# A change to a kernel

A Trainium2 kernel in raw Bass. Each change is traced through the code before it is run; then its result is given, and at the end why.

## The inputs

From the reference program:

~~~python
kernel_name = 'mk_metaformer_d1_conv_nhwc256_r2_977fab'
~~~

The reference program's inputs, by name, type and shape:

~~~text
x: float32 [4, 32, 32, 128]
L0_conv_w_offset: float32 [3, 3, 128, 27]
L0_conv_b_offset: float32 [27]
L0_conv_filt: float32 [128, 128, 3, 3]
L0_ffn_gate_w: float32 [128, 8]
L0_ffn_gate_b: float32 [8]
L0_ffn_W1: float32 [8, 128, 256]
L0_ffn_b1: float32 [8, 256]
L0_ffn_W2: float32 [8, 256, 128]
L0_ffn_b2: float32 [8, 128]
~~~

## The kernel

This version passes the check below. Parts that the changes do not touch are left out, as marked.

~~~python
from contextlib import ExitStack
import concourse.bass as bass
from concourse import mybir
F32 = mybir.dt.float32
BF16 = mybir.dt.bfloat16
I32 = mybir.dt.int32
U32 = mybir.dt.uint32
ALU = mybir.AluOpType
ACT = mybir.ActivationFunctionType
AX_X = mybir.AxisListType.X
P = 128
IMAGES, SIDE = 4, 32
C = 128
TAPS = 9
OFFS = 3 * TAPS
TILE = 4
TILES = SIDE // TILE
BANDS = IMAGES * SIDE // TILE
BPI = BANDS // IMAGES
REACH = 2
HALO = REACH + 1
WIN = TILE + 2 * HALO
Q = WIN * WIN
PADDED = SIDE + 2 * HALO
BORDER_ROWS = PADDED - 1
PITCH = SIDE + HALO
# ... lines 27 to 33 stand in the diff
PARTS = 3
SLOT = PARTS * HATS
# ... lines 36 to 39 left out
EXPERTS, HID = 8, 256
HALVES = HID // P
BLOCK = 256
SUBS = BLOCK // P
IDLE = P * BANDS + BLOCK
# ... lines 45 to 59 stand in the diff
T_BLKROW = T_BLK + BLOCKS
# ... lines 61 to 65 left out
SLOW_LINKS = 55
def window_constants():
# ... lines 68 to 74 left out
    rel = np.zeros((P, TAPS, 2, WIN), np.float32)
# ... lines 76 to 79 left out
    spread = np.zeros((2, PARTS, 2, WIN, 2, 2, Q), np.float32)
    q = np.arange(Q)
    for odd in range(2):
        for part in range(PARTS):
            spread[odd, part, 0, q % WIN, odd, 0, q] = 1
            spread[odd, part, 1, q // WIN, odd, 1, q] = 1
    spread = spread.reshape(2 * SLOT, 4 * Q)
    fold = np.zeros((4, 32, OFFS), np.float32)
    fold[:, np.arange(OFFS), np.arange(OFFS)] = 1
    base = np.zeros((BANDS, P, 2 * TAPS + 2), np.float32)
# ... lines 90 to 93 left out
    e = np.arange(EXPERTS)
# ... lines 95 to 104 stand in the diff
        "fold": fold.reshape(P, OFFS),
        "base": base,
        "ident": np.eye(P, dtype=np.float32),
        "before": np.triu(np.ones((P, P), np.float32), 1),
# ... lines 109 to 117 stand in the diff
        def sem(name):
            return ctx.enter_context(nc.semaphore(name))
# ... lines 120 to 126 stand in the diff
        fold_sb = sb("fold_sb", [P, OFFS])
        ident_sb = sb("ident_sb", [P, P])
        identb_sb = sb("identb_sb", [P, P], BF16)
        before_f = sb("before_f", [P, P])
# ... lines 131 to 137 stand in the diff
        filt_sb = sb("filt_sb", [C, TAPS, C])
        gw_sb = sb("gw_sb", [C, EXPERTS])
        gb_sb = sb("gb_sb", [P, EXPERTS])
        w_all = sb("w_all", [P, EXPERTS, WROW])
        eps_c = sb("eps_c", [P, 1])
        eps_t = sb("eps_t", [P, 1])
        ones = sb("ones", [P, 1])
        warm = sb("warm", [P, 1])
        zero = sb("zero", [ZERO_ROWS, 2 * HALO * C])
        wide = sb("wide", [P, 4 * TAPS * C])
        x_nat = wide[:, 0:BANDS * C].rearrange("p (b c) -> p b c", c=C)
        x1 = sb("x1", [P, BANDS, C])
# ... lines 150 to 156 stand in the diff
        rs8 = sb("rs8", [P, BANDS])
# ... lines 158 to 168 left out
        S = sb("S", [Q, 2, TAPS * P])
        xwin = sb("xwin", [Q, 2, TILES, C])
        samp = sb("samp", [C, 2, TAPS, P])
        st1 = sb("st1", [P, 2, 6])
# ... lines 173 to 178 stand in the diff
        pos = sb("pos", [P, 2 * TAPS])
        posi = sb("posi", [P, 2 * TAPS], I32)
        posf = sb("posf", [P, 2 * TAPS])
        over = sb("over", [P, 2 * TAPS])
# ... lines 183 to 192 left out
        top = sb("top", [P, 2, EXPERTS])
# ... lines 194 to 197 left out
        place = sb("place", [P, EXPERTS])
        placed = sb("placed", [P, 2, EXPERTS])
# ... lines 200 to 208 stand in the diff
        tri_t = sb("tri_t", [1, EXPERTS, EXPERTS])
        upto = sb("upto", [1, EXPERTS])
        past = sb("past", [1, BLOCKS, EXPERTS])
# ... lines 212 to 228 stand in the diff
        for name in (
# ... lines 230 to 232 left out
            "offs_ready mask_ready near_ready near_psum far_ready dve_stat8 dve_hat dve_stat dve_rstd dve_slow "
# ... lines 234 to 245 stand in the diff
        block = ctx.enter_context(nc.Block())
# ... lines 247 to 259 left out
        def settle(eng):
            eng.sem_inc(s.settled, 1)
        def block_at(turn, place):
            return turn * RING + place, place % RING, turn + place // RING
        TURNS = BLOCKS // RING
        REST = BLOCKS - TURNS * RING
        def block_loop(eng, step):
            for place in range(RING):
                step(0, place)
            with eng.Fori(1, TURNS) as turn:
                for place in range(RING):
                    step(turn, place)
            for place in range(REST):
                step(TURNS, place)
        def previous(turn, place):
            return (turn - 1, RING - 1) if place == 0 else (turn, place - 1)
        def is_first(turn, place):
            return isinstance(turn, int) and turn * RING + place == 0
        def is_last(turn, place):
            return isinstance(turn, int) and turn * RING + place == BLOCKS - 1
# ... lines 280 to 287 stand in the diff
# ... lines 288 to 296 left out
        def at_least(eng, semaphore, value):
            if not isinstance(value, int) or value > 0:
                eng.wait_ge(semaphore, value)
        @block.sync
        def _(sp):
# ... lines 302 to 332 left out
            def pad_image():
# ... lines 334 to 345 left out
                for m in range(IMAGES):
                    cells = xpad[m, HALO:HALO + SIDE, HALO:HALO + SIDE, :].rearrange("(b r) (t d) c -> r d t b c",
                                                                                     r=TILE, d=TILE)
                    for r in range(TILE):
                        for d in range(TILE):
                            first = SIDE * r + TILES * d
# ... lines 352 to 357 stand in the diff
            store_lines(0, half, half, s.xn_stored_first)
            store_lines(1, 0, BPI, s.xn_stored_rest)
            sp.wait_ge(s.gap_written, 16 * (IMAGES + 1))
# ... lines 361 to 363 left out
            store_lines(2, 0, BPI, s.xn_stored_rest)
# ... lines 365 to 372 stand in the diff
            flag = is_far(sp)
            with sp.If(flag):
                pad_image()
# ... lines 376 to 402 stand in the diff
                             ).then_inc(rows_arrived[slot], 16)
            def load_blocks(turn, places):
                rows = list(first_rows(turn, places[0], 1))
                for at, place in enumerate(places):
                    if at + 1 == len(rows) and not is_last(turn, place):
                        rows += first_rows(turn, place + 1, min(2, len(places) - at))
                    load_weights(turn, place, rows[at])
# ... lines 410 to 416 stand in the diff
            sp.wait_ge(s.scat_even, 32 * (BANDS // 2))
            sp.wait_ge(s.scat_odd, 32 * (BANDS // 2))
            sp.wait_ge(s.pads_written, 16 * EXPERTS)
# ... lines 420 to 423 left out
            with sp.Fori(0, TURNS // 2) as i:
# ... lines 425 to 445 stand in the diff
            nc.gpsimd.memset(woff_sb[:, :, :], 0.0).then_inc(s.zeroed, 1)
            nc.gpsimd.memset(eps_c[:, :], LN_C_EPS).then_inc(s.zeroed, 1)
            nc.gpsimd.memset(ones[:, :], 1.0).then_inc(s.zeroed, 1)
            nc.gpsimd.memset(xnT[:, :, :, :], 0.0).then_inc(s.zeroed, 1)
            nc.gpsimd.memset(eps_t[:, :], LN_T_EPS).then_inc(s.zeroed, 1)
            nc.gpsimd.memset(mask[:, :, :, :], 1.0).then_inc(s.zeroed, 1)
# ... lines 452 to 457 stand in the diff
# ... lines 458 to 474 left out
            def pack(b, par):
# ... lines 476 to 478 left out
                if not isinstance(b, int):
# ... lines 480 to 491 stand in the diff
                        routed, bass.IndirectOffsetOnAxis(slot[:, par, c2:c2 + 1], 0), payload[:, par, c2, :], None
                    ).then_inc((s.scat_even, s.scat_odd)[par], 16)
# ... lines 494 to 516 left out
            with pool.Else():
# ... lines 518 to 531 left out
# ... lines 532 to 552 stand in the diff
# ... lines 553 to 623 left out
            def evacuate_samples(b, par, g):
                at_least(act, s.e_psum, b - 1)
                act.wait_ge(s.samp_psum, b * 3 + g + 1)
                nc.scalar.activation(
                    sample_view(par, g),
                    bank[5 + (par + g) % 2][:, 0:GROUPS[g] * TAPS * TT].rearrange(
# ... lines 630 to 637 stand in the diff
            for u in range(3):
# ... lines 639 to 657 stand in the diff
                    if not known or b >= 1:
                        copy_y(b, par, 0)
# ... lines 660 to 665 stand in the diff
                    if not known or b + 1 < BANDS:
# ... lines 667 to 670 left out
                    if not known or b + 2 < BANDS:
# ... lines 672 to 680 stand in the diff
            def evacuate_rows(turn, place):
                i, slot, uses = block_at(turn, place)
                act.wait_ge(s.rowsT_psum, i + 1)
                at_least(act, s.h_psum, i - (RING - 1))
                nc.scalar.activation(rowsT[:, slot, :], bank[slot][:, 0:BLOCK], ACT.Copy).then_inc(s.rowsT_ready, 1)
            def gelu(turn, place):
# ... lines 687 to 689 left out
                for h in range(HALVES):
                    nc.scalar.activation(hid[:, slot, h, :], bank[RING + slot][:, h * BLOCK:(h + 1) * BLOCK], ACT.Gelu,
                                         bias=w_blk[:, slot, HID + h:HID + h + 1]).then_inc(s.h_ready, 1)
            def block_step(turn, place):
# ... lines 694 to 712 stand in the diff
                bands = range(m * BPI, (m + 1) * BPI)
# ... lines 714 to 773 left out
            def residual(b, par, link):
# ... lines 775 to 783 left out
                else:
                    dve.wait_ge(s.dve_stat, b + 1)
                    settle(dve)
                    nc.vector.bn_aggr(mv1[:, par, :], st1[:, par, :]).then_inc(s.mean1_ready, 1)
            def normalise(b, par):
# ... lines 789 to 801 stand in the diff
                if link == 0:
                    dve.wait_ge(s.l_psum, b + 1)
                    nc.vector.tensor_tensor(lg[:, par, :], bank[4][:, 0:EXPERTS], gb_sb[:, :], ALU.add
                                            ).then_inc(s.route, 1)
                    return
# ... lines 807 to 817 stand in the diff
                        table_sb[:, T_RANK:T_RANK + EXPERTS].unsqueeze(1).broadcast_to([P, 2, EXPERTS]),
                        topi[:, par, 0:2].unsqueeze(2).broadcast_to([P, 2, EXPERTS]), ALU.is_equal
                    ).then_inc(s.route, 1)
# ... lines 821 to 827 left out
            def place_rows(b, par, link):
                if no_band(b):
                    return
                if link == 0:
                    dve.wait_ge(s.place_psum, b + 1)
                    nc.vector.tensor_tensor(place[:, :], bank[7][:, 256:256 + EXPERTS],
                                            table_sb[:, T_REGION:T_REGION + EXPERTS], ALU.add).then_inc(s.place_ready, 1)
                elif link == 1:
                    dve.wait_ge(s.place_ready, b + 1)
                    nc.vector.tensor_tensor(placed[:, :, :], chosen[:, par, :, :],
                                            place[:, :].unsqueeze(1).broadcast_to([P, 2, EXPERTS]), ALU.mult
                                            ).then_inc(s.placed_ready, 1)
                elif link == 2:
# ... lines 841 to 852 stand in the diff
            for m in range(IMAGES):
# ... lines 854 to 874 left out
            with dve.If(flag):
                def gathered_band(b, par):
# ... lines 877 to 914 left out
# ... lines 915 to 921 stand in the diff
                with dve.Fori(1, BANDS // 2) as i:
                    gathered_band(i * 2, 0)
                    gathered_band(i * 2 + 1, 1)
            with dve.Else():
                def step(b, par, _):
# ... lines 927 to 935 left out
                    if not known or b >= 1:
# ... lines 937 to 944 stand in the diff
# ... lines 945 to 950 left out
# ... lines 951 to 964 stand in the diff
                m[0] += 1
                dve.wait_ge(s.plan_step, m[0])
# ... lines 967 to 983 left out
            then(nc.vector.tensor_reduce(blk_e[:, :], past[:, :, :], AX_X, ALU.add))
# ... lines 985 to 1012 stand in the diff
                                      ).then_inc(s.to_ready, 1)
# ... lines 1014 to 1042 stand in the diff
            pe.wait_ge(s.zeroed, N_CLEARED)
# ... lines 1044 to 1206 left out
            pe.wait_ge(s.route, BANDS * 6)
            nc.tensor.matmul(bank[6][:, 0:EXPERTS], every_sb[:, :], seen[:, 0, :], start=True, stop=True
                             ).then_inc(s.count_psum, 1)
# ... lines 1210 to 1216 stand in the diff
            def up(turn, place):
                i, slot, uses = block_at(turn, place)
                pe.wait_ge(w_arrived[slot], uses * 16 + 16)
                pe.wait_ge(s.rowsT_ready, i + 1)
                at_least(pe, s.h_ready, (i - (RING - 1)) * HALVES)
                for h in range(HALVES):
# ... lines 1223 to 1247 stand in the diff
    import concourse.bacc as bacc
    from concourse.bass_utils import run_bass_kernel_spmd
    x = np.asarray(x)
    rows = x.reshape(BANDS, TILE, TILES, TILE, C).transpose(0, 1, 3, 2, 4).reshape(BANDS, P, C)
    tiles = x.reshape(BANDS, TILE, TILES, TILE, C).transpose(0, 2, 1, 3, 4).reshape(BANDS, P, C)
    w2 = np.asarray(L0_ffn_W2).reshape(EXPERTS, HALVES, P, C).transpose(2, 0, 1, 3)
# ... lines 1254 to 1261 stand in the diff
        "x_tiles": tiles,
# ... lines 1263 to 1270 left out
    arrays = {k: np.ascontiguousarray(v) for k, v in arrays.items()}
# ... lines 1272 to 1279 stand in the diff
~~~

## The check

Each version is built for the chip and then run in the instruction-level simulator with its race detector on. The run must end, and the outputs must be finite and agree with the reference within bounds. A version can fail by a data race, a semaphore race, a deadlock, NaN or inf, wrong values, a read of memory that it has not written, or a refusal by the build. The simulator fills memory that was never written with NaN and refuses most reads of bytes that still belong to an earlier tile.

## Change 1, to the kernel above

~~~diff
--- before.py
+++ after.py
@@ -27,7 +27,7 @@
 STRIP_ROWS = HALO + IMAGES * PITCH
 WINDOW_PARTS = ((0, HALO, TILES - 1), (HALO, HALO + TILE, 0), (HALO + TILE, WIN, 1))
 WINDOW_LOADS = len(WINDOW_PARTS)
-ZERO_ROWS = 40
+ZERO_ROWS = 128
 GAP_PARTS = 16
 OUTSIDE = 1e4
 HATS = 2 * WIN
@@ -45,15 +45,18 @@
 REGION_BITS = 13
 REGION = 1 << REGION_BITS
 IDLE_ROW = (EXPERTS - 1) * REGION + IDLE
-assert IDLE + BLOCK <= REGION
 BLOCKS = (2 * P * BANDS + EXPERTS * (BLOCK - 1)) // BLOCK
-ROW = C + 1
-W_UP = HID + HALVES
-WROW = W_UP + HALVES * C + C
+IDLE_BLOCKS = BLOCKS - 2 * P * BANDS // BLOCK
+LAST_ROW = IDLE_ROW + (IDLE_BLOCKS - 1) * BLOCK
+assert LAST_ROW + BLOCK <= EXPERTS * REGION
+TRASH_ROWS = (1 + IDLE_BLOCKS) * BLOCK
+ROW = C + 2
+TRASH = P * BANDS
+W_B2 = HID + HALVES
+W_KEPT = W_B2 + C
+WROW = W_KEPT + HALVES * C
 RING = 4
 SP_PADS = EXPERTS // 2
-GB = 4
-BACK = 4
 T_RANK, T_REGION, T_THRESH = 0, EXPERTS, 2 * EXPERTS
 T_TRI = T_THRESH + P * BANDS // BLOCK
 T_BLK = T_TRI + EXPERTS * EXPERTS
@@ -95,10 +98,11 @@
     table = np.concatenate([
         e, e * REGION, np.arange(P * BANDS // BLOCK) * BLOCK, np.tril(np.ones((EXPERTS, EXPERTS))).ravel(),
         np.arange(BLOCKS), np.arange(BLOCKS) * BLOCK]).astype(np.float32)
-    token = np.arange(BANDS)[None, :, None] * P + p[:, None, None]
-    dest = (token + np.arange(2) * (P * BANDS)).astype(np.int32)
+    dest = (np.arange(BANDS)[None, :] * P + p[:, None]).astype(np.int32)[:, :, None]
     padding = np.zeros((P, SUBS, ROW), np.int32)
-    padding[:, :, C] = 2 * P * BANDS + np.arange(SUBS) * P + p[:, None]
+    padding[:, :, C] = TRASH + np.arange(SUBS) * P + p[:, None]
+    idle = np.zeros((IDLE_BLOCKS * BLOCK, ROW), np.int32)
+    idle[:, C] = TRASH + BLOCK + np.arange(IDLE_BLOCKS * BLOCK)
     return {
         "rel": rel.reshape(P, TAPS * HATS),
         "spread": spread,
@@ -109,9 +113,10 @@
         "table": np.broadcast_to(table, (P, T_COLS)).copy(),
         "dest": dest,
         "padding": padding,
+        "idle": idle,
     }
 def program(nc, x_rows, x_tiles, w_offset, b_offset, filt, gate_w, gate_b, experts,
-            rel, spread, fold, base, ident, before, table, dest, padding, out):
+            rel, spread, fold, base, ident, before, table, dest, padding, idle, out):
     with ExitStack() as ctx:
         def sb(name, shape, dt=F32):
             return ctx.enter_context(nc.sbuf_tensor(name, shape, dt))
@@ -120,7 +125,6 @@
         lines = nc.dram_tensor("lines", [STRIP_ROWS, SIDE, C], F32, kind="Internal").ap()
         xpad = nc.dram_tensor("xpad", [IMAGES, PADDED, PADDED, C], F32, kind="Internal").ap()
         routed = nc.dram_tensor("routed", [EXPERTS * REGION, ROW], F32, kind="Internal").ap()
-        result = nc.dram_tensor("result", [2 * P * BANDS + BLOCK, C], F32, kind="Internal").ap()
         rel_sb = sb("rel_sb", [P, TAPS * HATS])
         spread_f = sb("spread_f", [2 * SLOT, 4, Q])
         spread_sb = sb("spread_sb", [2 * SLOT, 4, Q], BF16)
@@ -131,7 +135,7 @@
         before_sb = sb("before_sb", [P, P], BF16)
         every_sb = sb("every_sb", [P, P], BF16)
         table_sb = sb("table_sb", [P, T_COLS])
-        dest_sb = sb("dest_sb", [P, BANDS, 2], I32)
+        dest_sb = sb("dest_sb", [P, BANDS, 1], I32)
         padding_sb = sb("padding_sb", [P, SUBS, ROW], I32)
         woff_sb = sb("woff_sb", [C, TAPS, 32])
         boff_sb = sb("boff_sb", [P, OFFS])
@@ -150,7 +154,6 @@
         xnT = sb("xnT", [C, 2, SIDE + 2, SIDE + 2])
         offs = sb("offs", [P, BANDS, OFFS])
         mask = sb("mask", [P, BANDS, TAPS, 2])
-        top_all = sb("top_all", [P, BANDS, EXPERTS])
         st8 = sb("st8", [P, BANDS, 6])
         mv8 = sb("mv8", [P, BANDS, 2])
         sd8 = sb("sd8", [P, BANDS])
@@ -173,6 +176,10 @@
         mv1 = sb("mv1", [P, 2, 2])
         sd1 = sb("sd1", [P, 2])
         rs1 = sb("rs1", [P, 2])
+        ntop = sb("ntop", [P, 2])
+        e_top = sb("e_top", [P, 2, EXPERTS])
+        e_sum = sb("e_sum", [P, 2])
+        e_inv = sb("e_inv", [P, 2])
         xn2 = sb("xn2", [P, 2, C])
         xn2T = sb("xn2T", [C, 2, P])
         base_sb = sb("base_sb", [P, 2 * TAPS + 2])
@@ -200,9 +207,6 @@
         slot_f = sb("slot_f", [P, 2])
         slot = sb("slot", [P, 2, 2], U32)
         payload = sb("payload", [P, 2, 2, ROW])
-        e_all = sb("e_all", [P, BANDS, EXPERTS])
-        e_sum = sb("e_sum", [P, BANDS])
-        share = sb("share", [P, 2, BANDS])
         count = sb("count", [1, EXPERTS])
         over_t = sb("over_t", [1, EXPERTS, P * BANDS // BLOCK])
         nblk = sb("nblk", [1, EXPERTS])
@@ -212,17 +216,17 @@
         past_n = sb("past_n", [1, BLOCKS, EXPERTS])
         blk_e = sb("blk_e", [1, BLOCKS])
         blk_first = sb("blk_first", [1, BLOCKS])
+        blk_idle = sb("blk_idle", [1, BLOCKS])
         blk_row = sb("blk_row", [1, BLOCKS])
         blk_i = sb("blk_i", [1, BLOCKS], I32)
+        blk_ahead = sb("blk_ahead", [1, BLOCKS], I32)
         pad_row = sb("pad_row", [1, EXPERTS], I32)
-        w_blk = sb("w_blk", [P, RING, WROW])
+        w_blk = sb("w_blk", [P, RING, W_KEPT])
         rows_in = sb("rows_in", [P, RING, SUBS, ROW])
         to = sb("to", [P, RING, SUBS], I32)
         rowsT = sb("rowsT", [C, RING, BLOCK])
         hid = sb("hid", [P, RING, HALVES, BLOCK])
         y = sb("y", [P, RING, SUBS, C])
-        y_back = wide[:, 0:BACK * 2 * GB * C].rearrange("p (r c2 b c) -> p r c2 b c", r=BACK, c2=2, b=GB)
-        res = sb("res", [P, BACK, GB, C])
         bank = [ctx.enter_context(nc.psum_tensor(f"bank{n}", [P, 512], F32)) for n in range(8)]
         bank4b = bank[4][:, :].bitcast(BF16)
         S_ = {}
@@ -234,12 +238,11 @@
             "pool_step dist_ready hat_ready hi_ready hat3_ready hatT_psum hatT_ready y_psum x_psum y_ready S_ready "
             "win_even win_odd samp_psum samp_act e_psum x1_ready std1_ready mean1_ready xn2_ready "
             "t_psum xn2T_ready l_psum base_free base_loaded idx_ready gathered gsum_ready g_psum samp_slow "
-            "route stashed place_psum place_ready placed_ready slot_f_ready slot_ready payload_ready scat_even scat_odd "
-            "exp_in exp_out warmed share_step count_psum plan_step pad_ready plan_ready idle_written pads_written "
+            "route place_psum place_ready placed_ready slot_f_ready slot_ready payload_ready scat_even scat_odd "
+            "warmed out_begun ln_ready ntop_ready e_ready inv_ready share_ready count_psum plan_step pad_ready plan_ready idle_written pads_written "
             "rows_in_0 rows_in_1 rows_in_2 rows_in_3 w_in_0 w_in_1 w_in_2 w_in_3 "
-            "rowsT_psum rowsT_ready h_psum h_ready y_psum2 to_ready y_done "
-            "sent_0 sent_1 sent_2 sent_3 back_0 back_1 back_2 back_3 scaled res_step res_ready "
-            "stored_0 stored_1 stored_2 stored_3"
+            "rowsT_psum rowsT_ready h_psum h_ready y_psum2 to_ready y_sum y_done "
+            "sent_0 sent_1 sent_2 sent_3"
         ).split():
             S_[name] = sem(name)
         s = type("Sems", (), S_)
@@ -280,8 +283,6 @@
         rows_arrived = (s.rows_in_0, s.rows_in_1, s.rows_in_2, s.rows_in_3)
         w_arrived = (s.w_in_0, s.w_in_1, s.w_in_2, s.w_in_3)
         sent = (s.sent_0, s.sent_1, s.sent_2, s.sent_3)
-        back_arrived = (s.back_0, s.back_1, s.back_2, s.back_3)
-        stored = (s.stored_0, s.stored_1, s.stored_2, s.stored_3)
         x_arrived = (s.x_in_0, s.x_in_1, s.x_in_2, s.x_in_3)
         def image_rows(m):
             return x_nat[:, m * BPI:(m + 1) * BPI, :]
@@ -352,6 +353,10 @@
                             sp.dma_start(cells[r, d], image_rows(m)[first:first + TILES]).then_inc(s.padded, 16)
                 sp.wait_ge(s.border_written, 16 * (2 * IMAGES + 1))
                 sp.wait_ge(s.padded, 16 * IMAGES * TILE * TILE)
+            def begin_out(b):
+                at_least(sp, s.x1_ready, b + 1)
+                settle(sp)
+                sp.dma_start(out[bass.ds(b * P, P), :], x1[:, b, :]).then_inc(s.out_begun, 16)
             def load_experts(e):
                 sp.dma_start(w_all[:, e:e + 2, :], experts[:, e:e + 2, :]).then_inc(s.experts_loaded, 16)
             store_lines(0, 0, half, s.xn_stored_first)
@@ -365,8 +370,7 @@
             store_lines(3, 0, BPI, s.xn_stored_rest)
             sp.dma_start(x1[:, :, :], x_tiles.rearrange("b p c -> p b c")).then_inc(s.x1_loaded, 16)
             sp.wait_ge(s.consts_loaded, 16 * N_CONSTS)
-            sp.dma_start(routed[IDLE_ROW:IDLE_ROW + BLOCK, :].rearrange("(j p) w -> p j w", p=P),
-                         padding_sb[:, :, :].bitcast(F32)).then_inc(s.idle_written, 16)
+            sp.dma_start(routed[IDLE_ROW:LAST_ROW + BLOCK, :], idle.bitcast(F32)).then_inc(s.idle_written, 16)
             for e in range(0, EXPERTS, 2):
                 load_experts(e)
             sp.wait_ge(s.xn_stored_rest, 16 * (IMAGES - 1))
@@ -376,27 +380,34 @@
                 with sp.Fori(0, BANDS) as b:
                     sp.wait_ge(s.base_free, b + 1)
                     sp.dma_start(base_sb[:, :], base[b]).then_inc(s.base_loaded, 16)
+                    begin_out(b)
             with sp.Else():
                 for b in range(2, BPI):
                     load_windows(b, b % 2, 0, TILE * b)
+                    if b >= 3:
+                        begin_out(b - 3)
                 with sp.Fori(1, IMAGES) as m:
                     for r in range(BPI):
                         load_windows(m * BPI + r, r % 2, m, TILE * r)
+                        begin_out(m * BPI + (r - 3))
+                for b in range(BANDS - 3, BANDS):
+                    begin_out(b)
             sp.wait_ge(s.pad_ready, 1)
             for e in range(SP_PADS):
                 write_padding(sp, e)
             def first_rows(turn, place, n):
                 _, rows = nc.values_load_multi_w_load_instructions(
                     blk_i[0:1, bass.ds(turn * RING + place, n)], engines=[mybir.EngineType.SP],
-                    min_val=0, max_val=IDLE_ROW)
+                    min_val=0, max_val=LAST_ROW)
                 return rows
             def load_weights(turn, place, row):
                 i, slot, uses = block_at(turn, place)
                 expert = nc.s_assert_within(row >> REGION_BITS, 0, EXPERTS - 1)
-                at_least(sp, s.y_done, i - (RING - 1))
-                sp.dma_start(w_blk[:, slot, :], w_all[:, expert, :]).then_inc(w_arrived[slot], 16)
+                at_least(sp, s.y_sum, i - (RING - 1))
+                sp.dma_start(w_blk[:, slot, :], w_all[:, expert, 0:W_KEPT]).then_inc(w_arrived[slot], 16)
             def load_rows(turn, place, row):
                 i, slot, uses = block_at(turn, place)
+                at_least(sp, s.y_done, (i - (RING - 1)) * SUBS)
                 at_least(sp, s.rowsT_psum, i - (RING - 1))
                 at_least(sp, s.to_ready, i - (RING - 1))
                 sp.dma_start(rows_in[:, slot, :, :], routed[bass.ds(row, BLOCK), :].rearrange("(j p) w -> p j w", p=P)
@@ -410,7 +421,7 @@
                     if not is_last(turn, place):
                         load_rows(turn, place + 1, rows[at + 1])
             sp.wait_ge(s.experts_loaded, 16 * (EXPERTS // 2))
-            sp.wait_ge(s.plan_ready, 1)
+            sp.wait_ge(s.plan_ready, 2)
             row, = first_rows(0, 0, 1)
             load_weights(0, 0, row)
             sp.wait_ge(s.idle_written, 16)
@@ -425,21 +436,7 @@
                 load_blocks(i * 2 + 1, range(2 * RING))
             load_blocks(TURNS, range(REST))
             for slot in range(RING):
-                sp.wait_ge(sent[slot], 16 * SUBS * (TURNS + (slot < REST)))
-            back = result[0:2 * P * BANDS, :].rearrange("(c g b p) d -> c g p b d", c=2, b=GB, p=P)
-            out_v = out.rearrange("(g b) p c -> g p b c", b=GB)
-            def load_back(g):
-                for c2 in range(2):
-                    sp.dma_start(y_back[:, g % BACK, c2], back[c2, g]).then_inc(back_arrived[g % BACK], 16)
-            for g in range(BACK):
-                load_back(g)
-            for g in range(BANDS // GB):
-                sp.wait_ge(s.res_ready, g + 1)
-                sp.dma_start(out_v[g], res[:, g % BACK, :, :]).then_inc(stored[g % BACK], 16)
-                if g + BACK < BANDS // GB:
-                    load_back(g + BACK)
-            for slot in range(BACK):
-                sp.wait_ge(stored[slot], 16 * (BANDS // GB // BACK))
+                sp.wait_ge(sent[slot], 16 + 16 * SUBS * (TURNS + (slot < REST)))
         @block.gpsimd
         def _(pool):
             nc.gpsimd.memset(zero[:, :], 0.0).then_inc(s.zeroed, 1)
@@ -452,6 +449,11 @@
             nc.gpsimd.memset(hat3[:, :, TAPS, :], 0.0).then_inc(s.zeroed, 1)
             nc.gpsimd.memset(every_sb[:, :], 1.0).then_inc(s.zeroed, 1)
             nc.gpsimd.memset(seen[:, 0, :], 0.0).then_inc(s.zeroed, 1)
+            pool.wait_ge(s.zeroed, 1)
+            part = TRASH_ROWS // RING
+            for n in range(RING):
+                nc.gpsimd.dma_start(out[TRASH + n * part:TRASH + (n + 1) * part, :].rearrange(
+                    "(p r) c -> p (r c)", p=P), zero[:, 0:part * C // P]).then_inc(sent[n], 16)
             pool.wait_ge(s.early_loaded, 16 * N_EARLY)
             pool.wait_ge(s.consts_loaded, 16 * N_CONSTS)
             nc.gpsimd.tensor_copy(spread_sb[:, :, :], spread_f[:, :, :]).then_inc(s.tables_ready, 1)
@@ -480,12 +482,15 @@
                     settle(pool)
                 nc.gpsimd.tensor_copy(payload[:, par, :, 0:C], xn2[:, par, :].unsqueeze(1).broadcast_to([P, 2, C])
                                       ).then_inc(s.payload_ready, 1)
-                nc.gpsimd.tensor_copy(payload[:, par, :, C:C + 1].bitcast(I32), dest_sb[:, b, :].unsqueeze(2)
+                nc.gpsimd.tensor_copy(payload[:, par, :, C:C + 1].bitcast(I32),
+                                      dest_sb[:, b, :].unsqueeze(2).broadcast_to([P, 2, 1])
                                       ).then_inc(s.payload_ready, 1)
             def scatter(b, par):
                 pool.wait_ge(s.slot_ready, b + 1)
                 settle(pool)
                 pool.wait_ge(s.payload_ready, b * 2 + 2)
+                settle(pool)
+                pool.wait_ge(s.share_ready, b + 1)
                 settle(pool)
                 for c2 in range(2):
                     nc.gpsimd.indirect_dma_start(
@@ -532,21 +537,32 @@
                 pack(BANDS - 1, 1)
                 scatter(BANDS - 2, 0)
                 scatter(BANDS - 1, 1)
-            def send(turn, place):
+            pool.wait_ge(s.plan_ready, 2)
+            pool.wait_ge(s.out_begun, 16 * BANDS)
+            for n in range(RING):
+                pool.wait_ge(sent[n], 16)
+            def blocks_ahead(turn, place, n):
+                _, values = nc.values_load_multi_w_load_instructions(
+                    blk_ahead[0:1, bass.ds(turn * RING + place, n)], engines=[mybir.EngineType.Pool],
+                    min_val=0, max_val=BLOCKS)
+                return values
+            def send(turn, place, ahead):
                 i, slot, uses = block_at(turn, place)
-                pool.wait_ge(s.y_done, i + 1)
+                for other in range(RING):
+                    pool.wait_ge(sent[other], ((ahead + (RING - 1 - other)) >> 2) * (16 * SUBS) + 16)
                 pool.wait_ge(s.to_ready, i + 1)
                 settle(pool)
                 for j in range(SUBS):
+                    pool.wait_ge(s.y_done, i * SUBS + (j + 1))
+                    settle(pool)
                     nc.gpsimd.indirect_dma_start(
-                        result, bass.IndirectOffsetOnAxis(to[:, slot, j:j + 1].bitcast(U32), 0), y[:, slot, j, :],
-                        None, bounds_check=2 * P * BANDS - 1, oob_is_err=False
-                    ).then_inc(sent[slot], 16)
+                        out, bass.IndirectOffsetOnAxis(to[:, slot, j:j + 1].bitcast(U32), 0), y[:, slot, j, :],
+                        None, compute_op=ALU.add).then_inc(sent[slot], 16)
             with pool.Fori(0, TURNS) as turn:
-                for place in range(RING):
-                    send(turn, place)
-            for place in range(REST):
-                send(TURNS, place)
+                for place, ahead in enumerate(blocks_ahead(turn, 0, RING)):
+                    send(turn, place, ahead)
+            for place, ahead in enumerate(blocks_ahead(TURNS, 0, REST)):
+                send(TURNS, place, ahead)
         @block.scalar
         def _(act):
             def load(dst, src, loaded):
@@ -630,8 +646,17 @@
                         "c (t k p) -> c t k p", k=TAPS, p=TT), ACT.Copy).then_inc(s.samp_act, 1)
             def std_band(b, par):
                 act.wait_ge(s.mean1_ready, b + 1)
-                nc.scalar.activation(sd1[:, par:par + 1], mv1[:, par, 1:2], ACT.Sqrt,
-                                     bias=eps_t[:, :]).then_inc(s.std1_ready, 1)
+                nc.scalar.activation(sd1[:, par:par + 1], mv1[:, par, 1:2], ACT.Ln,
+                                     bias=eps_t[:, :]).then_inc(s.ln_ready, 1)
+                act.wait_ge(s.ln_ready, b + 1)
+                at_least(act, s.xn2_ready, b - 1)
+                nc.scalar.activation(rs1[:, par:par + 1], sd1[:, par:par + 1], ACT.Exp, scale=-0.5
+                                     ).then_inc(s.std1_ready, 1)
+            def exp_top(b, par):
+                act.wait_ge(s.ntop_ready, b + 1)
+                at_least(act, s.share_ready, b - 1)
+                nc.scalar.activation(e_top[:, par, :], top[:, par, :], ACT.Exp, bias=ntop[:, par:par + 1],
+                                     accum_out=e_sum[:, par:par + 1]).then_inc(s.e_ready, 1)
             def evacuate_tokens(b, par):
                 act.wait_ge(s.t_psum, b + 1)
                 nc.scalar.activation(xn2T[:, par, :], bank[4][:, 0:P], ACT.Copy).then_inc(s.xn2T_ready, 1)
@@ -639,19 +664,22 @@
                 copy_y(0, 0, u)
             for m in range(1, IMAGES):
                 mask_image(m)
-            act.wait_ge(s.warmed, 1)
-            nc.scalar.activation(warm[:, :], ones[:, :], ACT.Sqrt).then_inc(s.warmed, 1)
+            nc.scalar.preload_act_table_set("natural_log_exp_and_others")
             flag = is_far(act)
             with act.If(flag):
-                with act.Fori(0, BANDS // 2) as i:
-                    for par in range(2):
-                        b = i * 2 + par
-                        for k in range(TAPS):
-                            act.wait_ge(s.g_psum, b * TAPS + k + 1)
-                            nc.scalar.activation(samp[:, par, k, :], bank[k % 2][:, 0:P], ACT.Copy
-                                                 ).then_inc(s.samp_slow, 1)
-                        std_band(b, par)
-                        evacuate_tokens(b, par)
+                def gathered_band(b, par):
+                    for k in range(TAPS):
+                        act.wait_ge(s.g_psum, b * TAPS + k + 1)
+                        nc.scalar.activation(samp[:, par, k, :], bank[k % 2][:, 0:P], ACT.Copy
+                                             ).then_inc(s.samp_slow, 1)
+                    std_band(b, par)
+                    evacuate_tokens(b, par)
+                    exp_top(b, par)
+                for b in range(2):
+                    gathered_band(b, b)
+                with act.Fori(1, BANDS // 2) as i:
+                    gathered_band(i * 2, 0)
+                    gathered_band(i * 2 + 1, 1)
             with act.Else():
                 def step(b, par, _):
                     known = isinstance(b, int)
@@ -660,6 +688,8 @@
                         copy_y(b, par, 1)
                     if not known or b >= 2:
                         evacuate_tokens(b - 2, par)
+                    if not known or b >= 3:
+                        exp_top(b - 3, 1 - par)
                     if not known or b >= 1:
                         copy_y(b, par, 2)
                     evacuate_samples(b, par, 0)
@@ -672,9 +702,12 @@
                         hi_part(b + 2, par)
                     evacuate_samples(b, par, 2)
                 band_loop(act, step)
+                exp_top(BANDS - 3, 1)
                 evacuate_tokens(BANDS - 2, 0)
                 std_band(BANDS - 1, 1)
+                exp_top(BANDS - 2, 0)
                 evacuate_tokens(BANDS - 1, 1)
+                exp_top(BANDS - 1, 1)
             act.wait_ge(s.pad_ready, 1)
             for e in range(SP_PADS, EXPERTS):
                 write_padding(act, e)
@@ -694,19 +727,10 @@
                 if not is_last(turn, place):
                     evacuate_rows(turn, place + 1)
                 gelu(turn, place)
-            act.wait_ge(s.exp_in, 1)
-            nc.scalar.activation(e_all[:, :, :], e_all[:, :, :], ACT.Exp).then_inc(s.exp_out, 1)
-            act.wait_ge(s.warmed, 2)
+            act.wait_ge(s.warmed, 1)
             nc.scalar.activation(warm[:, :], ones[:, :], ACT.Gelu).then_inc(s.warmed, 1)
             evacuate_rows(0, 0)
             block_loop(act, block_step)
-            act.wait_ge(s.share_step, 3)
-            for g in range(BANDS // GB):
-                act.wait_ge(back_arrived[g % BACK], 32 * (g // BACK + 1))
-                for j in range(GB):
-                    second = y_back[:, g % BACK, 1, j, :]
-                    nc.scalar.activation(second, second, ACT.Copy, scale=share[:, 1, g * GB + j:g * GB + j + 1]
-                                         ).then_inc(s.scaled, 1)
         @block.vector
         def _(dve):
             def stats_image(m):
@@ -789,13 +813,11 @@
                 if no_band(b):
                     return
                 dve.wait_ge(s.std1_ready, b + 1)
-                nc.vector.reciprocal(rs1[:, par:par + 1], sd1[:, par:par + 1]).then_inc(s.dve_rstd, 1)
-                dve.wait_ge(s.dve_rstd, b + 1)
                 at_least(dve, s.t_psum, b - 1)
                 at_least(dve, s.payload_ready, 2 * (b - 1))
                 nc.vector.tensor_scalar(xn2[:, par, :], x1[:, b, :], mv1[:, par, 0:1], rs1[:, par:par + 1],
                                         ALU.subtract, ALU.mult).then_inc(s.xn2_ready, 1)
-            CHAIN = 6
+            CHAIN, PLACING = 6, 6
             def choose(b, par, link):
                 if no_band(b):
                     return
@@ -807,11 +829,14 @@
                 dve.wait_ge(s.route, b * CHAIN + link)
                 if link == 1:
                     settle(dve)
+                    at_least(dve, s.e_ready, b - 1)
+                    settle(dve)
                     nc.vector.max(top[:, par, :], lg[:, par, :]).then_inc(s.route, 1)
                 elif link == 2:
                     settle(dve)
                     nc.vector.max_index(topi[:, par, :], top[:, par, :], lg[:, par, :]).then_inc(s.route, 1)
-                    nc.vector.tensor_copy(top_all[:, b, :], top[:, par, :]).then_inc(s.stashed, 1)
+                    nc.vector.tensor_scalar(ntop[:, par:par + 1], top[:, par, 0:1], -1.0, None, ALU.mult
+                                            ).then_inc(s.ntop_ready, 1)
                 elif link == 3:
                     nc.vector.tensor_tensor(
                         chosen[:, par, :, :],
@@ -841,12 +866,19 @@
                     dve.wait_ge(s.placed_ready, b + 1)
                     at_least(dve, s.slot_ready, b)
                     nc.vector.tensor_reduce(slot_f[:, :], placed[:, :, :], AX_X, ALU.add).then_inc(s.slot_f_ready, 1)
-                else:
+                elif link == 3:
                     dve.wait_ge(s.slot_f_ready, b + 1)
                     if not isinstance(b, int) or b >= 2:
                         dve.wait_ge((s.scat_even, s.scat_odd)[par],
                                     (b // 2) * 32 if isinstance(b, int) else (b - par) * 16)
                     nc.vector.tensor_copy(slot[:, par, :], slot_f[:, :]).then_inc(s.slot_ready, 1)
+                elif link == 4:
+                    dve.wait_ge(s.e_ready, b + 1)
+                    nc.vector.reciprocal(e_inv[:, par:par + 1], e_sum[:, par:par + 1]).then_inc(s.inv_ready, 1)
+                else:
+                    dve.wait_ge(s.inv_ready, b + 1)
+                    nc.vector.tensor_scalar(payload[:, par, :, C + 1], e_top[:, par, 0:2], e_inv[:, par:par + 1], None,
+                                            ALU.mult).then_inc(s.share_ready, 1)
             def run(chain, b, par, links):
                 for link in links:
                     chain(b, par, link)
@@ -915,7 +947,7 @@
                     run(residual, b, par, range(3))
                     normalise(b, par)
                     run(choose, b, par, range(CHAIN))
-                    run(place_rows, b, par, range(4))
+                    run(place_rows, b, par, range(PLACING))
                 dve.sem_inc(s.base_free, 1)
                 for b in range(2):
                     gathered_band(b, b)
@@ -937,8 +969,10 @@
                         multiply(b, par, 2)
                     place_rows(b - 3, other, 3)
                     residual(b - 1, other, 0)
+                    place_rows(b - 3, other, 4)
                     choose(b - 2, par, 0)
                     hats(b + 2, par, 0)
+                    place_rows(b - 3, other, 5)
                     residual(b - 1, other, 1)
                     choose(b - 2, par, 1)
                     hats(b + 2, par, 1)
@@ -951,14 +985,14 @@
                     normalise(b - 1, other)
                 band_loop(dve, step)
                 b = BANDS - 1
-                run(place_rows, b - 2, 1, range(4))
+                run(place_rows, b - 2, 1, range(PLACING))
                 choose(b - 1, 0, 0)
                 run(residual, b, 1, range(3))
                 run(choose, b - 1, 0, range(1, CHAIN))
                 normalise(b, 1)
-                run(place_rows, b - 1, 0, range(4))
+                run(place_rows, b - 1, 0, range(PLACING))
                 run(choose, b, 1, range(CHAIN))
-                run(place_rows, b, 1, range(4))
+                run(place_rows, b, 1, range(PLACING))
             m = [0]
             def then(ins):
                 ins.then_inc(s.plan_step, 1)
@@ -985,28 +1019,23 @@
             then(nc.vector.tensor_tensor(past_n[:, :, :], past[:, :, :],
                                          nblk[:, :].unsqueeze(1).broadcast_to([1, BLOCKS, EXPERTS]), ALU.mult))
             then(nc.vector.tensor_reduce(blk_first[:, :], past_n[:, :, :], AX_X, ALU.add))
+            nc.vector.scalar_tensor_tensor(blk_ahead[:, :], blk_e[:, :], float(EXPERTS), blk_first[:, :],
+                                           ALU.is_lt, ALU.mult).then_inc(s.plan_ready, 1)
             then(nc.vector.scalar_tensor_tensor(blk_row[:, :], blk_first[:, :], -float(BLOCK), row_of(T_BLKROW, BLOCKS),
                                                 ALU.mult, ALU.add))
             then(nc.vector.scalar_tensor_tensor(blk_row[:, :], blk_e[:, :], float(REGION), blk_row[:, :],
                                                 ALU.mult, ALU.add))
-            nc.vector.tensor_scalar(blk_i[:, :], blk_row[:, :], float(IDLE_ROW), None, ALU.min
-                                    ).then_inc(s.plan_ready, 1)
-            dve.wait_ge(s.stashed, BANDS)
-            nc.vector.tensor_tensor(e_all[:, :, :], top_all[:, :, :],
-                                    top_all[:, :, 0:1].broadcast_to([P, BANDS, EXPERTS]), ALU.subtract
-                                    ).then_inc(s.exp_in, 1)
-            dve.wait_ge(s.exp_out, 1)
-            nc.vector.tensor_reduce(e_sum[:, :], e_all[:, :, :], AX_X, ALU.add).then_inc(s.share_step, 1)
-            dve.wait_ge(s.share_step, 1)
-            nc.vector.reciprocal(share[:, 0, :], e_sum[:, :]).then_inc(s.share_step, 1)
-            dve.wait_ge(s.share_step, 2)
-            nc.vector.tensor_tensor(share[:, 1, :], e_all[:, :, 1], share[:, 0, :], ALU.mult).then_inc(s.share_step, 1)
+            then(nc.vector.tensor_scalar(blk_idle[:, :], blk_e[:, :], float(EXPERTS), float(IDLE - REGION),
+                                         ALU.is_ge, ALU.mult))
+            nc.vector.tensor_tensor(blk_i[:, :], blk_row[:, :], blk_idle[:, :], ALU.add).then_inc(s.plan_ready, 1)
+            def sent_before(slot, uses):
+                at_least(dve, sent[slot], uses * (16 * SUBS) + 16 if not isinstance(uses, int) or uses > 0 else 0)
             def keep_dest(turn, place):
                 i, slot, uses = block_at(turn, place)
                 dve.wait_ge(rows_arrived[slot], uses * 16 + 16)
                 if not isinstance(i, int):
                     settle(dve)
-                at_least(dve, sent[slot], uses * (16 * SUBS))
+                sent_before(slot, uses)
                 if not isinstance(i, int):
                     settle(dve)
                 nc.vector.tensor_copy(to[:, slot, :].unsqueeze(2), rows_in[:, slot, :, C:C + 1].bitcast(I32)
@@ -1014,29 +1043,20 @@
             def finish(turn, place):
                 i, slot, uses = block_at(turn, place)
                 dve.wait_ge(s.y_psum2, i + 1)
-                at_least(dve, sent[slot], uses * (16 * SUBS))
-                b2_row = w_blk[:, slot, WROW - C:].unsqueeze(1).broadcast_to([P, SUBS, C])
+                sent_before(slot, uses)
+                b2_row = w_blk[:, slot, W_B2:].unsqueeze(1).broadcast_to([P, SUBS, C])
                 nc.vector.tensor_tensor(y[:, slot, :, :], bank[slot][:, BLOCK:2 * BLOCK].rearrange(
-                    "p (j c) -> p j c", c=C), b2_row, ALU.add).then_inc(s.y_done, 1)
+                    "p (j c) -> p j c", c=C), b2_row, ALU.add).then_inc(s.y_sum, 1)
+                dve.wait_ge(s.y_sum, i + 1)
+                for j in range(SUBS):
+                    nc.vector.tensor_scalar(y[:, slot, j, :], y[:, slot, j, :], rows_in[:, slot, j, C + 1:C + 2], None,
+                                            ALU.mult).then_inc(s.y_done, 1)
             def block_step(turn, place):
                 finish(turn, place)
                 if not is_last(turn, place):
                     keep_dest(turn, place + 1)
             keep_dest(0, 0)
             block_loop(dve, block_step)
-            dve.wait_ge(s.share_step, 3)
-            for g in range(BANDS // GB):
-                group_slot, uses = g % BACK, g // BACK
-                dve.wait_ge(back_arrived[group_slot], 32 * (uses + 1))
-                at_least(dve, stored[group_slot], 16 * uses)
-                for j in range(GB):
-                    b = g * GB + j
-                    nc.vector.scalar_tensor_tensor(res[:, group_slot, j, :], y_back[:, group_slot, 0, j, :], share[:, 0, b:b + 1],
-                                                   x1[:, b, :], ALU.mult, ALU.add).then_inc(s.res_step, 1)
-                dve.wait_ge(s.res_step, g * GB + GB)
-                dve.wait_ge(s.scaled, g * GB + GB)
-                nc.vector.tensor_tensor(res[:, group_slot, :, :], res[:, group_slot, :, :], y_back[:, group_slot, 1, :, :], ALU.add
-                                        ).then_inc(s.res_ready, 1)
         @block.tensor
         def _(pe):
             pe.wait_ge(s.early_loaded, 16 * N_EARLY)
@@ -1210,7 +1230,7 @@
             def transpose_rows(turn, place):
                 i, slot, uses = block_at(turn, place)
                 pe.wait_ge(rows_arrived[slot], uses * 16 + 16)
-                at_least(pe, s.y_done, i - (RING - 1))
+                at_least(pe, s.y_sum, i - (RING - 1))
                 for j in range(SUBS):
                     last = nc.tensor.transpose(bank[slot][:, j * P:(j + 1) * P], rows_in[:, slot, j, 0:C], ident_sb[:, :])
                 last.then_inc(s.rowsT_psum, 1)
@@ -1223,25 +1243,39 @@
                     last = nc.tensor.matmul(bank[RING + slot][:, h * BLOCK:(h + 1) * BLOCK],
                                             w_blk[:, slot, h * P:(h + 1) * P], rowsT[:, slot, :], start=True, stop=True)
                 last.then_inc(s.h_psum, 1)
-            def down(turn, place):
+            def experts_of(first, n):
+                _, rows = nc.values_load_multi_w_load_instructions(
+                    blk_i[0:1, bass.ds(first, n)], engines=[mybir.EngineType.PE],
+                    min_val=0, max_val=LAST_ROW)
+                return [nc.s_assert_within(row >> REGION_BITS, 0, EXPERTS - 1) for row in rows]
+            def down(turn, place, expert):
                 i, slot, uses = block_at(turn, place)
                 pe.wait_ge(s.h_ready, i * HALVES + HALVES)
                 for j in range(SUBS):
                     for h in range(HALVES):
                         last = nc.tensor.matmul(bank[slot][:, BLOCK + j * C:BLOCK + (j + 1) * C],
                                                 hid[:, slot, h, j * P:(j + 1) * P],
-                                                w_blk[:, slot, W_UP + h * C:W_UP + (h + 1) * C],
+                                                w_all[:, expert, W_KEPT + h * C:W_KEPT + (h + 1) * C],
                                                 start=(h == 0), stop=(h == HALVES - 1))
                 last.then_inc(s.y_psum2, 1)
-            def block_step(turn, place):
-                up(turn, place)
-                if not is_last(turn, place):
-                    transpose_rows(turn, place + 1)
-                if not is_first(turn, place):
-                    down(*previous(turn, place))
+            def blocks(turn, n):
+                begun = is_first(turn, 0)
+                for place in range(n):
+                    up(turn, place)
+                    if place == 0:
+                        experts = [None] + experts_of(0, n - 1) if begun else experts_of(turn * RING - 1, n)
+                    if not is_last(turn, place):
+                        transpose_rows(turn, place + 1)
+                    if place > 0 or not begun:
+                        down(*previous(turn, place), experts[place])
+            pe.wait_ge(s.plan_ready, 2)
             transpose_rows(0, 0)
-            block_loop(pe, block_step)
-            down(TURNS, REST - 1)
+            blocks(0, RING)
+            with pe.Fori(1, TURNS) as turn:
+                blocks(turn, RING)
+            blocks(TURNS, REST)
+            expert, = experts_of(BLOCKS - 1, 1)
+            down(TURNS, REST - 1, expert)
 def kernel(x, L0_conv_w_offset, L0_conv_b_offset, L0_conv_filt, L0_ffn_gate_w, L0_ffn_gate_b,
            L0_ffn_W1, L0_ffn_b1, L0_ffn_W2, L0_ffn_b2):
     import numpy as np
@@ -1254,8 +1288,8 @@
     experts = np.concatenate([
         np.asarray(L0_ffn_W1).transpose(1, 0, 2),
         np.asarray(L0_ffn_b1).reshape(EXPERTS, HALVES, P).transpose(2, 0, 1),
+        np.broadcast_to(np.asarray(L0_ffn_b2), (P, EXPERTS, C)),
         w2.reshape(P, EXPERTS, HALVES * C),
-        np.broadcast_to(np.asarray(L0_ffn_b2), (P, EXPERTS, C)),
     ], axis=2)
     arrays = {
         "x_rows": rows,
@@ -1272,8 +1306,8 @@
     nc = bacc.Bacc("TRN2", target_bir_lowering=False, num_devices=1)
     args = {k: nc.dram_tensor(f"in_{k}", v.shape, mybir.dt.from_np(v.dtype), kind="ExternalInput").ap()
             for k, v in arrays.items()}
-    out = nc.dram_tensor("out_tiles", (BANDS, P, C), F32, kind="ExternalOutput").ap()
+    out = nc.dram_tensor("out_tiles", (TRASH + TRASH_ROWS, C), F32, kind="ExternalOutput").ap()
     program(nc, **args, out=out)
     result = run_bass_kernel_spmd(nc, [{f"in_{k}": v for k, v in arrays.items()}], core_ids=[0])
     got = result.results[0]["out_tiles"]
-    return got.reshape(BANDS, TILES, TILE, TILE, C).transpose(0, 2, 1, 3, 4).reshape(IMAGES, SIDE, SIDE, C)
+    return got[:P * BANDS].reshape(BANDS, TILES, TILE, TILE, C).transpose(0, 2, 1, 3, 4).reshape(IMAGES, SIDE, SIDE, C)
~~~

### Trace

1. Hunks in order.
- Constants: ZERO_ROWS 128, seven idle blocks, ROW 130, W_B2 and W_KEPT, TRASH rows.
- `dest`, `padding` and `idle` become rows of `out`; `result`, `top_all`, `e_all`, `share`, `res` and `y_back` go.
- New: `ntop`, `e_top`, `e_inv`, `blk_idle`, `blk_ahead`, and semaphores; `e_sum` and `w_blk` shrink.
- SP: `begin_out`, DRAM-to-DRAM idle rows, new waits, final drain.
- Pool: zeroes the trash rows, packs, waits on share, sends with add.
- ACT: Ln/Exp rstd, `exp_top`, a table preload.
- DVE: `ntop`, links 4 and 5, plan, `y_sum` and `y_done`.
- PE: `down` reads `w_all` by register.
- Host: column order, `out` shape.

2. Sizes. BANDS = 32, BLOCKS = 10232//256 = 39, IDLE_BLOCKS = 7, IDLE = 4352. IDLE + 7·256 = 6144, under 8192. TRASH = 4096, TRASH_ROWS = 2048, part = 512, so `zero[:, 0:512]` fits 768 columns and "(p r) c" gives r = 4. Space falls: `res` alone frees 8192 B per partition, `w_blk` 4096 B. A net of eight semaphores is removed.

3. Plan. Does an idle block get a legal row? blk_e = 8 gives 256(i − first) + 8·8192 + (4352 − 8192), which is IDLE_ROW + 256(i − first). At least 32 blocks are real, so i − first ≤ 6 and the row is at most LAST_ROW. `blk_ahead` reads `blk_first` after its `then` waited on `plan_step`; `blk_i` reads `blk_idle` after the same kind of wait. Both increment `plan_ready` from DVE, and SP, Pool and PE all wait for 2. Closed.

4. Accumulate collisions. Each accumulating DMA may lose an addend if another access of its bytes is in flight, as the Trainium skill's DMA page states. Which rows can meet? A token sits once in each of two experts. Blocks of one expert hold disjoint tokens. A block of the next expert waits `sent[other] >= ((ahead + (RING - 1 - other)) >> 2) * 32 + 16`. For ahead = 5: slot 0 gives (8>>2)=2, blocks 0 and 4; slot 1 gives 7>>2 = 1, block 1; slot 3 gives 5>>2 = 1, block 3. The count is exact.
Padding rows TRASH..TRASH+255 appear only in an expert's last block, ordered by the same wait. Idle rows are all different. Within one DMA the indices are unique.

5. Can a later block's increments fill that count early? Block 8 in slot 0 is sent only after `y_done`, and DVE's `finish` for block 8 waits `sent[0] >= 2*32+16` first. So blocks 0 and 4 had already landed. The two DMAs j = 0, 1 share a semaphore, but every wait is for both in full. The initial 16 of each slot is waited for before the sends.

6. Base of `out`. `begin_out(b)` waits `x1_ready >= b+1`, and Pool waits `out_begun >= 512`, all 32 DMAs. Coverage: b = 3..7 gives 0..4, the Fori gives 5..28, the tail gives 29..31. Does SP stall the windows? `load_windows(b)` is issued before `begin_out(b-3)`, and residual of b−3 runs in DVE step b−2, which needs no window past b. The far branch needs only base b for band b. No cycle there.

7. Row layout. x1[:, b, :] goes to rows b·128 + p, and `dest` is b·128 + p. The host takes `got[:4096]`. Column C+1 of padding and idle rows is 0, so they add finite zeros. Expert 7's padding ends at most at 7·8192 + 4352 = IDLE_ROW, clear of the idle rows.

8. Weights. The host order W1, b1, b2, W2 gives offsets 0, 256, 258, 386, matching `W_B2` and `W_KEPT`. `w_blk[:, slot, W_B2:]` is 128 wide. PE reads `w_all` without its own wait on `experts_loaded`: is that ordered? `up` waits `w_arrived`, whose DMA SP issued after `wait_ge(s.experts_loaded, ...)`, so yes. Indexing: first turn [None, e0, e1, e2]; turn 5 loads 19..22 for blocks 19..22; rest loads 35..37, then 38. Right.

9. Ring reuse. `load_weights` waits `y_sum >= i−3`, so block i−4 has read b2; PE and ACT reads of it precede that. `load_rows` waits `y_done >= (i−3)*2`, block i−4's share column being used. `transpose_rows` waits `y_sum`, after which DVE no longer reads that PSUM bank. The multiply in place waits `y_sum >= i+1`. SP issues rows i+1 after weights i, and block i−3's `y_done` needs neither, so no stall.

10. Rstd. Ln to `sd1`, wait `ln_ready`, then Exp with scale −0.5 gives (var+eps)^−0.5. Overwriting `rs1` waits `xn2_ready >= b-1`, band b−2's reader. DVE waits `std1_ready`, one increment a band. The preload names a set that the skill's ScalarE page lists as holding exp and ln; that the builder method exists is not shown.

11. Softmax. `max` gives all eight values sorted, so `accum_out` is the full sum. `top` and `ntop` are overwritten only after `e_ready >= b-1`; `e_top` and `e_sum` only after `share_ready >= b-1`. Link 5 writes payload column C+1 after link 3 waited for band b−2's scatters, and Pool writes only columns 0..C. `scatter` waits `share_ready >= b+1`. Every hazard named has its wait.

12. Deadlock in the pipelined step? DVE link 4 of band b−3 in step b needs `exp_top(b-3)`, placed in ACT step b after `evacuate_tokens(b-2)`. That needs `ntop` from DVE step b−1 and share of b−5. The lines before it in ACT step b are `copy_y` and evacuation; `std_band`, which needs DVE step b's residual, is not among them. Tail: ACT's exp 29, tokens 30, std 31, exp 30, tokens 31, exp 31 matches DVE's place 29, choose 30, normalise 31, place 30, choose 31, place 31. Pool's scatter position in its loop is left out; it now waits two links later than `slot_ready`, and between those links DVE runs residual, choose and hats link 0, whose waits are partly unseen.

13. Removed waits: `back`, `stored`, `exp_in`, `share_step` go with all their users. Final drain is 16 + 32·(9 + (slot<3)), which matches 39 blocks. `warmed` now counts 1 before Gelu.

14. Weighing: no fault follows from the printed lines. The riskiest access is the accumulating scatter into `out`, closed by the `sent[other]` waits and `out_begun`. Remaining doubt lies in the unseen Pool loop and the register-indexed operands. The forecast is a pass.

Verdict before the run: it passes the check (chance of passing: 80 in 100).

### Result

The version passed the check. It also gave the right result on a Trainium2 chip.

## Why change 1 passed

A near version failed with a data race:

~~~text
RaceCondition: Single-core race (core 0)
READ(out_tiles) without proper synchronization with prior op WRITE(out_tiles) that updates sent_0 to 320, but this READ only waited on sent_0 >= 304. Both are SDMA packets (numbered per (queue, engine) ring, over the whole run, in the order their producers registered them): prior is packet #140 on SWDGE queue 0 (qPoolDynamic) engine 0; current is packet #142 on SWDGE queue 0 (qPoolDynamic) engine 0: same ring (engine 0), but no packet from #140 up to (not including) #142 carries DMB, and a bit on the later packet itself orders nothing before it. Remedy: DMB on the earlier packet (or one betwee [cut]
[cut]
~~~

From that version to this one (the hunks that bear on the fault; 6 others are left out):

~~~diff
--- before.py
+++ after.py
@@ -46,6 +46,9 @@
 REGION = 1 << REGION_BITS
 IDLE_ROW = (EXPERTS - 1) * REGION + IDLE
-assert IDLE + BLOCK <= REGION
 BLOCKS = (2 * P * BANDS + EXPERTS * (BLOCK - 1)) // BLOCK
+IDLE_BLOCKS = BLOCKS - 2 * P * BANDS // BLOCK
+LAST_ROW = IDLE_ROW + (IDLE_BLOCKS - 1) * BLOCK
+assert LAST_ROW + BLOCK <= EXPERTS * REGION
+TRASH_ROWS = (1 + IDLE_BLOCKS) * BLOCK
 ROW = C + 2
 TRASH = P * BANDS
@@ -99,4 +102,6 @@
     padding = np.zeros((P, SUBS, ROW), np.int32)
     padding[:, :, C] = TRASH + np.arange(SUBS) * P + p[:, None]
+    idle = np.zeros((IDLE_BLOCKS * BLOCK, ROW), np.int32)
+    idle[:, C] = TRASH + BLOCK + np.arange(IDLE_BLOCKS * BLOCK)
     return {
         "rel": rel.reshape(P, TAPS * HATS),
@@ -364,6 +371,5 @@
             sp.dma_start(x1[:, :, :], x_tiles.rearrange("b p c -> p b c")).then_inc(s.x1_loaded, 16)
             sp.wait_ge(s.consts_loaded, 16 * N_CONSTS)
-            sp.dma_start(routed[IDLE_ROW:IDLE_ROW + BLOCK, :].rearrange("(j p) w -> p j w", p=P),
-                         padding_sb[:, :, :].bitcast(F32)).then_inc(s.idle_written, 16)
+            sp.dma_start(routed[IDLE_ROW:LAST_ROW + BLOCK, :], idle.bitcast(F32)).then_inc(s.idle_written, 16)
             for e in range(0, EXPERTS, 2):
                 load_experts(e)
@@ -1014,11 +1020,13 @@
                                          nblk[:, :].unsqueeze(1).broadcast_to([1, BLOCKS, EXPERTS]), ALU.mult))
             then(nc.vector.tensor_reduce(blk_first[:, :], past_n[:, :, :], AX_X, ALU.add))
-            nc.vector.tensor_copy(blk_ahead[:, :], blk_first[:, :]).then_inc(s.plan_ready, 1)
+            nc.vector.scalar_tensor_tensor(blk_ahead[:, :], blk_e[:, :], float(EXPERTS), blk_first[:, :],
+                                           ALU.is_lt, ALU.mult).then_inc(s.plan_ready, 1)
             then(nc.vector.scalar_tensor_tensor(blk_row[:, :], blk_first[:, :], -float(BLOCK), row_of(T_BLKROW, BLOCKS),
                                                 ALU.mult, ALU.add))
             then(nc.vector.scalar_tensor_tensor(blk_row[:, :], blk_e[:, :], float(REGION), blk_row[:, :],
                                                 ALU.mult, ALU.add))
-            nc.vector.tensor_scalar(blk_i[:, :], blk_row[:, :], float(IDLE_ROW), None, ALU.min
-                                    ).then_inc(s.plan_ready, 1)
+            then(nc.vector.tensor_scalar(blk_idle[:, :], blk_e[:, :], float(EXPERTS), float(IDLE - REGION),
+                                         ALU.is_ge, ALU.mult))
+            nc.vector.tensor_tensor(blk_i[:, :], blk_row[:, :], blk_idle[:, :], ALU.add).then_inc(s.plan_ready, 1)
             def sent_before(slot, uses):
                 at_least(dve, sent[slot], uses * (16 * SUBS) + 16 if not isinstance(uses, int) or uses > 0 else 0)
@@ -1299,5 +1307,5 @@
     args = {k: nc.dram_tensor(f"in_{k}", v.shape, mybir.dt.from_np(v.dtype), kind="ExternalInput").ap()
             for k, v in arrays.items()}
-    out = nc.dram_tensor("out_tiles", (P * BANDS + BLOCK, C), F32, kind="ExternalOutput").ap()
+    out = nc.dram_tensor("out_tiles", (TRASH + TRASH_ROWS, C), F32, kind="ExternalOutput").ap()
     program(nc, **args, out=out)
     result = run_bass_kernel_spmd(nc, [{f"in_{k}": v for k, v in arrays.items()}], core_ids=[0])
~~~

The easiest break was the idle blocks' accumulating send into `out`. The deciding rule is the Trainium skill's DMA page: an accumulate reads its destination and writes it later, so another access of those bytes must wait for its semaphore. The message applies the same order.

In the near version `float(IDLE_ROW)` clamped every idle block to one start row in `routed`, whose 256 padding rows named TRASH to TRASH+255. Idle blocks shared one `blk_ahead`, so the `sent` waits in `send` put none of them after another; only the ring's reuse wait orders blocks, and those are four apart. 304 = 9·32 + 16 is the slot 0 wait for `ahead` 33 to 36; 320 is one DMA more, block 36's j = 0. The reader is likely block 37's j = 0: the same rows, in flight together.

Here `idle[:, C] = TRASH + BLOCK + np.arange(IDLE_BLOCKS * BLOCK)` gives 7·256 = 1792 different rows, apart from the experts' padding. `blk_idle` moves idle block i to IDLE_ROW + 256·(i − first), so each reads its own rows. `out` grows to 4096 + 2048 rows. With no shared row the idle blocks need no mutual wait, and `ALU.is_lt` sets their `blk_ahead` to 0, leaving, of the `sent` waits in `send`, only the 16 for the zero fill. Real blocks keep theirs: each waits for all blocks of earlier experts, and blocks of one expert hold different tokens, padding only in the last.

The trace in hindsight. The forecast was right. Step 4 decided it: the `ahead` counts for real blocks plus "Idle rows are all different". Step 3 supplied the row formula; step 5 showed that later increments cannot fill a count early. Step 4 did not say that idle blocks carry `blk_ahead` 0, so that their `sent` waits in `send` cover only the zero fill; the different rows make that safe, and step 14 named the waits rather than those rows. The result settles the doubts that steps 10, 12 and 14 left open: the table preload, the Pool position of `scatter`, and the register-indexed operands. Step 12's Pool part rested on left-out lines.

To carry over. When a store becomes an accumulating DMA, list every pair of blocks that can name the same destination row, dummy and padding blocks included, and require for each pair either different rows or an order between the two, as the full-count semaphore waits give here.
